# A change to a kernel

A Trainium2 kernel in raw Bass. Each change is traced through the code before it is run; then its result is given, and at the end why.

## The inputs

From the reference program:

~~~python
kernel_name = 'mk_adaln_ffn_d4_seqx_r8_c55d27'
~~~

The reference program's inputs, by name, type and shape:

~~~text
x: float32 [64, 32, 512]
itok_B_3_7: int32 [64]
itok_B_2_6: int32 [64]
itok_Bx16_0_63: int32 [64, 16]
itok_B_207_1644: int32 [64]
itok_B_0_30: int32 [64]
L0_cond_weight: float32 [8, 512, 512]
L0_ffn_gate_w: float32 [512, 8]
L0_ffn_up_w: float32 [512, 1024]
L0_ffn_down_w: float32 [1024, 512]
L0_ffn_fc1_w: float32 [512, 256]
L0_ffn_fc2_w: float32 [256, 512]
L0_ffn_expert_w: float32 [256, 256]
L0_ffn_ln_gamma: float32 [512]
L0_ffn_ln_beta: float32 [512]
L1_cond_W_gate: float32 [1376, 512]
L1_cond_W_up: float32 [1376, 512]
L1_cond_W_down: float32 [512, 1376]
L1_cond_A_gate: float32 [1, 16, 16, 512]
L1_cond_B_gate: float32 [1, 16, 1376, 16]
L1_cond_A_up: float32 [1, 16, 16, 512]
L1_cond_B_up: float32 [1, 16, 1376, 16]
L1_cond_A_down: float32 [1, 16, 16, 1376]
L1_cond_B_down: float32 [1, 16, 512, 16]
L1_ffn_W_base: float32 [512, 512]
L1_ffn_b_base: float32 [512]
L1_ffn_W_gate: float32 [8, 512]
L1_ffn_W_thr: float32 [1, 512]
L1_ffn_b_thr: float32 [1]
L1_ffn_A: float32 [8, 16, 512]
L1_ffn_B: float32 [8, 512, 16]
L2_cond_Wq: float32 [4096, 512]
L2_cond_Wk: float32 [1024, 512]
L2_cond_Wv: float32 [1024, 512]
L2_cond_Wo: float32 [512, 4096]
L2_cond_q_norm_w: float32 [128]
L2_cond_k_norm_w: float32 [128]
L2_cond_k_cache: float32 [64, 32, 8, 128]
L2_cond_v_cache: float32 [64, 32, 8, 128]
L2_ffn_W_base: float32 [512, 512]
L2_ffn_b_base: float32 [512]
L2_ffn_W_router: float32 [8, 512]
L2_ffn_A: float32 [8, 16, 512]
L2_ffn_B: float32 [8, 512, 16]
L3_cond_weights: float32 [32, 32, 32]
L3_ffn_W: float32 [512, 512]
L3_ffn_bias: float32 [512]
L3_ffn_A: float32 [16, 16, 512]
L3_ffn_Bf: float32 [16, 512, 16]
L3_ffn_coeffs: float32 [16]
L3_ffn_scales: float32 [16]
~~~

## The kernel

This version passes the check below. Parts that the changes do not touch are left out, as marked.

~~~python
from contextlib import ExitStack
import itertools
import numpy as np
import concourse.bass as bass
from concourse import mybir
F32 = mybir.dt.float32
F32R = mybir.dt.float32r
I32 = mybir.dt.int32
U32 = mybir.dt.uint32
ALU = mybir.AluOpType
ACT = mybir.ActivationFunctionType
AX = mybir.AxisListType.X
P = 128
NT = 16
NB = 64
D = 512
FT = 11
SCALE = 1.0 / float(np.sqrt(128))
S_ = slice(None)
class Stage:
    def __init__(self, nc, name):
        self.nc, self.name = nc, name
        self.mem, self.marks = ExitStack(), ExitStack()
        self.sems = []
    def sb(self, name, shape, dt=F32):
        return self.mem.enter_context(self.nc.sbuf_tensor(f"{self.name}_{name}", shape, dt))
    def ps(self, name, shape):
        return self.mem.enter_context(self.nc.psum_tensor(f"{self.name}_{name}", shape, F32))
    def pair(self, name, shape):
        return self.sb(name + "H", shape, F32R), self.sb(name + "L", shape, F32R)
    def sem(self, name):
        s = self.marks.enter_context(self.nc.semaphore(f"{self.name}_{name}"))
        self.sems.append(s)
        return s
    def slots(self, name, n, shape, dt=F32, each=1, sems=None, bufs=None):
        return Slots(self, name, n, shape, dt, each, sems, bufs)
    def const(self, name, shape, dt=F32):
        return self.sb(name, shape, dt), self.sem(name)
    def clear(self, sp):
        for s in self.sems:
            sp.sem_clear(s)
class Slots:
    def __init__(self, st, name, n, shape, dt, each, sems, bufs):
        self.n, self.each = n, each
        self.bufs = bufs or [st.sb(f"{name}{i}", shape, dt) for i in range(n)]
        self.sems = sems or [st.sem(f"{name}{i}") for i in range(n)]
    def __getitem__(self, k):
        return self.bufs[k % self.n]
    def sem(self, k):
        return self.sems[k % self.n]
    def at(self, k, part=None):
        return 16 * (self.each * (k // self.n) + (part or self.each))
    def landed(self, k, part=None):
        return self.sem(k), self.at(k, part)
class Chain:
    def __init__(self, sem):
        self.sem, self.n = sem, 0
    def mark(self):
        self.n += 1
        return self.sem, 1
    def last(self):
        return self.sem, self.n
class Weights:
    def __init__(self, st, n, cols, tiles, name="stage", pooled=True, own=0, bufs=None, sems=None):
        self.tiles, self.pooled, self.own = tiles, pooled, own
        self.raw = st.slots(name, n, [P, cols], bufs=bufs, sems=sems)
# ... lines 67 to 86 left out
    def fetch(self, sp, k):
        if k >= self.raw.n:
            self.ready(sp, k - self.raw.n)
        sp.dma_start(self.view(k), self.tiles[k][2]).then_inc(self.raw.sem(k), 16)
# ... lines 91 to 94 left out
        h, l, _ = self.tiles[k]
        e.wait_ge(self.hi, k + 1)
        e.tensor_tensor(l, self.view(k), h.bitcast(F32), ALU.subtract).then_inc(self.lo_g if self.by_pool(k) else self.lo_v, 1)
class Front:
    def __init__(self, st, src, ident, ahead, dst, banks, sems=None, name="front", first=0, bufs=None):
        self.src, self.ident, self.dst, self.first = src, ident, dst, first
        self.nat = st.slots(name + "_nat", ahead, [P, D], sems=sems, bufs=bufs)
        self.ps = [b[:, :].rearrange("p (a n) -> p a n", a=4) for b in banks]
        self.turned, self.hi, self.lo = st.sem(name + "_turned"), st.sem(name + "_hi"), st.sem(name + "_lo")
    def fetch(self, sp, t):
        z = t - self.first
# ... lines 106 to 116 stand in the diff
        if z >= 2:
            pe.wait_ge(self.lo, z - 1)
        for k in range(4):
            i = pe.transpose(self.ps[t % 2][:, k, :], self.nat[z][:, k * P:(k + 1) * P], self.ident[:, :])
        i.then_inc(self.turned, 1)
    def high(self, act, t):
        act.wait_ge(self.turned, t - self.first + 1)
# ... lines 124 to 137 left out
    for _ in range(n):
# ... lines 139 to 141 left out
def fetch_base(sp, S, A, kind, k):
    sp.dma_start(S["quarters"][k].rearrange("p (a n) -> p a n", a=1), rows_of(A[f"base{kind}"], k, 1)).then_inc(S["base_in"][kind][k], 16)
def rows_of(ap, k0, kn):
    return ap.rearrange("(k p) o -> p k o", p=P)[:, k0:k0 + kn, :]
def row_bc(ap, n):
    return ap.rearrange("(a n) -> a n", a=1).broadcast_to([P, n])
def l0_cond(nc, A, S):
    st = Stage(nc, "l0c")
    NG = NB // 4 + 6
    NL = 4 * NG
    xs = st.sb("xs", [P, 4, 2048])
    W = st.pair("w", [P, 4, 8, D])
    NX = 9
    xm = [st.pair(f"xm{i}", [P, 4, P]) for i in range(NX)]
    room = S["stage"][0]
    y = st.slots("y", 2, None, bufs=S["quarters"][0:2])
    idr, idr_in = st.const("idr", [NB, NB], I32)
    idc, idc_in = st.const("idc", [NB, 1], I32)
    iota, iota_in = room[0:NB, 9, 0:NL], st.sem("iota")
# ... lines 161 to 171 stand in the diff
    w_hi, w_lo = st.sem("w_hi"), st.sem("w_lo")
    step, placed, tab_mm, tabled = (st.sem(n) for n in ("step", "placed", "tab_mm", "tabled"))
    x_hi, x_lo, mm, copied = st.sem("x_hi"), st.sem("x_lo"), st.sem("mm"), st.sem("copied")
    ident, ident_in = S["ident"]
    early = [S["ring"][:, 1024 * k:1024 * k + 1024] for k in range(3)]
# ... lines 177 to 180 left out
    with nc.Block() as block:
        @block.sync
        def _(sp):
            def matrices(qs):
                for q in qs:
                    k, a = q // 4, 2 * (q % 4)
                    sp.dma_start(w_tile(W[1], q).bitcast(F32),
                                 A["w0t"][a:a + 2, k * P:(k + 1) * P, :].rearrange("a p n -> p a n")).then_inc(w_in[q], 16)
            matrices(range(4))
# ... lines 190 to 210 stand in the diff
            def high(s):
                if s >= NG:
                    return
                if s >= NX:
                    act.wait_ge(mm, s - NX + 1)
                if s % 2 == 0:
                    act.reg_load(r[0:min(8, NL - 4 * s)], src[0:1, 4 * s:min(4 * s + 8, NL)])
                for j in range(4):
                    v = act.snap(r[4 * (s % 2) + j], min_val=0, max_val=NB - 1)
                    act.activation(lane(xm[s % NX][0], j), xs[:, :, bass.ds(v * 32, 32)], ACT.Copy).then_inc(x_hi, 1)
# ... lines 221 to 225 left out
            act.wait_ge(tabled, 1)
# ... lines 227 to 234 left out
            for k in range(3):
                act.wait_ge(S["up_in"][k], 16)
                act.activation(S["up_high"][:, k, :], early[k], ACT.Copy).then_inc(S["up_hi"], 1)
        @block.vector
        def _(dve):
            r = [dve.alloc_register(f"dvelane{m}") for m in range(8)]
            steps = Chain(step)
            def low(s):
# ... lines 243 to 246 left out
                for j in range(4):
# ... lines 248 to 250 left out
                    dve.tensor_tensor(l, xs[:, :, bass.ds(v * 32, 32)], h.bitcast(F32), ALU.subtract).then_inc(x_lo, 1)
# ... lines 252 to 255 left out
            def evict(s):
# ... lines 257 to 259 left out
                dve.tensor_copy(y[s][:, :], banks[s % 8][:, :]).then_inc(copied, 1)
            for z in (idr_in, idc_in, iota_in, icol_in):
                dve.wait_ge(z, 16)
            dve.tensor_copy(row[:, 0:NB], idr[:, :]).then_inc(*steps.mark())
            dve.tensor_copy(val[:, 1:2], idc[:, :]).then_inc(*steps.mark())
            dve.wait_ge(*steps.last())
            dve.scalar_tensor_tensor(row[:, 0:NB], row[:, 0:NB], 64.0, iota[:, 0:NB], ALU.mult, ALU.add).then_inc(*steps.mark())
            dve.scalar_tensor_tensor(val[:, 3:4], val[:, 1:2], 64.0, icol[:, :], ALU.mult, ALU.add).then_inc(*steps.mark())
            dve.wait_ge(*steps.last())
            dve.tensor_scalar(row[:, 0:NB], row[:, 0:NB], val[:, 3:4], None, ALU.is_lt).then_inc(*steps.mark())
            dve.wait_ge(*steps.last())
            dve.reduce_sum(val[:, 4:5], row[:, 0:NB], AX).then_inc(*steps.mark())
            dve.wait_ge(*steps.last())
# ... lines 273 to 285 stand in the diff
                low(s)
            for k in range(1, 4):
                weights(k)
            low(8)
            for s in range(NG):
                evict(s)
                low(s + NX)
# ... lines 293 to 304 stand in the diff
                return [pe.snap(r[m], min_val=0, max_val=7) * D for m in range(n)]
            def group(s, k, passes, first=False, last=False):
                at = own[s % 8] + k * 8 * D
                for m in passes:
                    a, z = xm[s % NX][m == 1], W[m == 2]
                    i = pe.matmul(banks[s % 8][:, :], a[:, k, :], z[:, :, :, :].rearrange("p k a n -> p (k a n)")[:, bass.ds(at, D)],
                                  start=first and m == passes[0], stop=last and m == passes[-1])
# ... lines 312 to 318 left out
            for s in range(8):
                pe.wait_ge(x_lo, 4 * s + 4)
# ... lines 321 to 330 left out
            for s in range(8, NG):
                pe.wait_ge(x_lo, 4 * s + 4)
                pe.wait_ge(copied, s - 7)
# ... lines 334 to 341 left out
class Lead:
    def __init__(self, S, mem):
        def tile(name, shape, dt=F32R):
            return mem.enter_context(S["nc"].sbuf_tensor("lead_" + name, shape, dt))
# ... lines 346 to 348 left out
        self.up = [S["up_high"], tile("upL", [P, 4, 1024])]
        self.fc1 = [tile("fc1" + q, [P, 4, 256]) for q in "HL"]
        self.mix = tile("mix", [P, 3072])
        self.y0 = tile("y0", [P, 2 * 4 * D])
        self.ring = [ring[:, 1024 * i:1024 * i + 1024] for i in range(3)]
        self.rows = ring[:, 0:2 * FT * P].rearrange("p (m n) -> p m n", m=2)
        self.bm, self.ids = tile("bm", [P, 256], F32), tile("ids", [1, NB], I32)
        self.banks = [mem.enter_context(S["nc"].psum_tensor(f"bank{i}", [P, D], F32)) for i in range(8)]
# ... lines 357 to 362 left out
        self.nat = [self.mix[:, 2048 + 512 * i:2560 + 512 * i].bitcast(F32) for i in range(2)]
# ... lines 364 to 371 left out
def l0_ffn(nc, A, S, before):
    st = Stage(nc, "l0f")
    ident, ident_in = S["ident"]
    lead = S["lead"]
    up, fc1 = lead.up, lead.fc1
# ... lines 377 to 380 left out
    rows = st.sb("rows", [P, P])
# ... lines 382 to 387 left out
    bet, bet_in = st.const("bet", [P, D])
    def part(pair, name, k0, kn):
        return *sl(pair, S_, slice(k0, k0 + kn), S_), rows_of(A[name], k0, kn)
    w = Weights(st, 3, 1024, [part(up, "up", k, 1) for k in range(4)] +
                [part(ex, "exT", 0, 2), part(fc2, "fc2", 0, 2), part(fc1, "fc1", 0, 4),
                 (gw[:, :, 0:8], gw[:, :, 8:16], rows_of(A["gw"], 0, 4))] +
                [part(down, "down", 2 * k, 2) for k in range(4)], own=3, bufs=lead.ring, sems=S["up_in"])
    w.hi = S["up_hi"]
    front = Front(st, S["y0"], ident, 4, lambda t: sl(yT[t // 4 % 2], S_, S_, slice(t % 4 * P, (t % 4 + 1) * P)),
                  lead.banks[6:8], S["gather_in"])
    pw = lead.banks[0:6]
    halves = (slice(0, P), slice(P, 256))
    w2 = Weights(st, 2, D, [(*lead.base[f][m], A[n][f].rearrange("p (k n) -> p k n", k=4))
                            for f in (2, 3, 0, 1) for m, n in enumerate(("wgT", "wuT"))] +
                 [(lead.aw[:, 8 * m:8 * m + 4, h], lead.aw[:, 8 * m + 4:8 * m + 8, h], rows_of(A[n], 0, 4)[:, :, h])
                  for m, n in enumerate(("agT", "auT")) for h in halves], name="stage2", pooled=False, bufs=front.nat.bufs[2:4])
    tokens = Front(st, S["x1"], ident, 2, lambda t: sl(fc1, S_, S_, slice(t * P, (t + 1) * P)), lead.banks[6:8],
                   name="tokens", bufs=front.nat.bufs[0:2])
# ... lines 406 to 413 left out
        st.sem(n) for n in ("fc_mm", "lat_hi", "lat_lo", "gate_mm", "rows_set", "row_copied", "row_turned", "logit", "top", "pair_sum"))
# ... lines 415 to 418 left out
    before_y, y_uses = S["y0_stores"]
    def extra(m):
        return {1: range(4, 8), 2: (8,), 3: (9,), 4: (10,), 5: (11,)}.get(m, ())
# ... lines 422 to 444 left out
            pe.wait_ge(summed, 4 * cb + t + 1)
    def bank(cb, i):
        return pw[(22 * cb + i) % 6]
# ... lines 448 to 453 stand in the diff
                if tt < NT:
                    if tt >= 3:
                        sp.wait_ge(*xr.landed(tt - 3, 2))
                    sp.dma_start(xr[tt][:, :], A["x"][tt * P:(tt + 1) * P, :]).then_inc(xr.sem(tt), 16)
            def lead_in(tt):
                if tt == 9:
                    sp.wait_ge(front.turned, NT)
# ... lines 461 to 464 left out
                if tt == 10:
                    w.ready_to(sp, 11)
                    sp.wait_ge(ids1_in, 16)
                    r8 = [sp.alloc_register(f"rows{m}") for m in range(8)]
                    sp.reg_load(r8, lead.ids[0:1, 0:8])
                    for j in range(8):
                        stack_row(sp, A, lead.rows, S["rows_in"][0], r8, j)
                        if j % 2:
                            w2.fetch(sp, 2 + j // 2)
# ... lines 474 to 483 stand in the diff
            x_tile(1)
            sp.dma_start(lead.ids[:, :], A["ids1"].rearrange("(a n) -> a n", a=1)).then_inc(ids1_in, 16)
            sp.dma_start(lead.bm[:, :], A["bmask"]).then_inc(bm_in, 16)
# ... lines 487 to 492 stand in the diff
                    v = sp.snap(r[j], min_val=0, max_val=31)
                    sp.dma_start(wg[32 * j:32 * j + 32, tt, :],
                                 A["w3"][bass.ds(v, 1), :, :].rearrange("a p n -> (a p) n")).then_inc(wg_in, 16)
# ... lines 496 to 499 left out
                lead_in(tt)
            sp.wait_ge(bm_in, 16)
        @block.gpsimd
# ... lines 503 to 523 stand in the diff
                if tt == NT - 1:
                    continue
                pool.wait_ge(normed, tt + 1)
                pool.tensor_tensor(h[:, :], h[:, :], gam[:, :], ALU.mult).then_inc(scaled, 1)
                pool.wait_ge(scaled, tt + 1)
                pool.tensor_tensor(h[:, :], h[:, :], bet[:, :], ALU.add).then_inc(shifted, 1)
        @block.scalar
        def _(act):
# ... lines 532 to 534 left out
            for cb in range(4):
                for m in range(8):
# ... lines 537 to 545 left out
                    if cb == 0:
                        for k in extra(m):
                            w.high(act, k)
                        if m >= 6:
                            z = m - 6
                            act.wait_ge(ex_mm, z + 1)
                            act.activation(exf[0][:, z, :], front.ps[z][:, :, :].rearrange("p a n -> p (a n)"), ACT.Copy).then_inc(ex_hi, 1)
# ... lines 553 to 568 left out
                for t in range(4):
                    act.activation(rows[32 * t:32 * t + 16, :], bank(cb, 10)[0:16, t * P:(t + 1) * P], ACT.Copy).then_inc(row_copied, 1)
# ... lines 571 to 587 left out
        def _(dve):
            def lead_stack():
# ... lines 590 to 594 left out
                for j in range(8):
                    v = dve.snap(r[j], min_val=0, max_val=15)
                    dve.tensor_copy(lead.ast[:, :, 16 * j:16 * j + 16], lead.aw[:, :, bass.ds(v * 16, 16)]).then_inc(stacked, 1)
# ... lines 598 to 603 left out
            for cb in range(4):
                for m in range(8):
# ... lines 606 to 608 left out
                    dve.scalar_tensor_tensor(r, bank(cb, m)[:, :], 0.0, r, ALU.max, ALU.mult).then_inc(squared, 1)
                    dve.wait_ge(h_hi, i + 1)
                    low_part(dve, sl(hT, S_, m, S_), r).then_inc(h_lo, 1)
                    if cb == 0:
# ... lines 613 to 615 left out
                        if m >= 6:
                            z = m - 6
                            dve.wait_ge(ex_hi, z + 1)
                            low_part(dve, sl(exf, S_, z, S_), front.ps[z][:, :, :].rearrange("p a n -> p (a n)")).then_inc(ex_lo, 1)
# ... lines 620 to 635 left out
                for t in range(4):
# ... lines 637 to 654 left out
                    dve.scalar_tensor_tensor(h, bank(cb, 12 + 3 * t)[:, :], s[:, 8:9], h, ALU.mult, ALU.add).then_inc(summed, 1)
# ... lines 656 to 662 left out
                    dve.tensor_scalar(h, h, s[:, 16:17], s[:, 19:20], ALU.subtract, ALU.mult).then_inc(normed, 1)
                    if tt == NT - 1:
# ... lines 665 to 667 left out
                        dve.tensor_tensor(h, h, gam[:, :], ALU.mult).then_inc(scaled, 1)
# ... lines 669 to 674 left out
        def _(pe):
# ... lines 676 to 678 left out
            for cb in range(4):
                y = yT[cb % 2]
                pe.wait_ge(front.lo, 4 * cb + 4)
                if cb == 0:
                    w.ready_to(pe, 3)
                for m in range(8):
                    bank_free(pe, 22 * cb + m)
                    mm3(pe, bank(cb, m)[:, :], [(sl(up, S_, k, slice(m * P, (m + 1) * P)), sl(y, S_, k, S_)) for k in range(4)]).then_inc(up_mm, 1)
# ... lines 687 to 743 left out
def l1_up(nc, A, S, before):
    st = Stage(nc, "l1u")
    ident, _ = S["ident"]
    C, NC = 256, 8
    lead = S["lead"]
# ... lines 749 to 762 left out
                pooled=False, bufs=S["quarters"] + [st.sb("stage4", [P, D])])
    def base_at(f):
        return 2 * f - 8
    front = Front(st, S["x1"], ident, 2, lambda t: sl(xT[t // 2 % 2], S_, S_, slice(t % 2 * P, (t % 2 + 1) * P)),
# ... lines 767 to 769 left out
    steps = [(c, f) for c in range(NC) for f in range(FT)]
# ... lines 771 to 961 left out
def l1_down(nc, A, S, before):
    st = Stage(nc, "l1d")
# ... lines 964 to 981 left out
    w = Weights(st, 4, None, [t for z in zip(base_tiles, lora_tiles) for t in z] +
                [(*sl(ahead.gates, S_, slice(k, k + 2), S_), rows_of(A[ahead.src], k, 2)) for k in (0, 2)], pooled=False,
                bufs=S["quarters"][0:2] + [st.sb(f"stage{i}", [P, D]) for i in (2, 3)], sems=S["wd_in"])
    a_hi, a_lo, a_used = (st.sem(n) for n in ("a_hi", "a_lo", "a_used"))
    stacked, t_mm, masked, t_hi, t_lo = (st.sem(n) for n in ("stacked", "t_mm", "masked", "t_hi", "t_lo"))
    b_hi, b_lo, out_mm, copied, copied_v, last_in = (st.sem(n) for n in ("b_hi", "b_lo", "out_mm", "copied", "copied_v", "last_in"))
# ... lines 988 to 999 left out
    with nc.Block() as block:
# ... lines 1001 to 1011 left out
            def fetch(cb, ks):
                for k in ks:
                    i = FT * cb + k
                    if k == (0 if cb else 2):
                        for n in range(2 * FT * cb + 18, 2 * FT * cb + 22):
                            sp.wait_ge(*before_a.landed(n))
                    if i >= 4:
                        sp.wait_ge(a_lo, i - 3)
                    sp.dma_start(raw[i][:, :], S["act"][k * P:(k + 1) * P, cb * D:(cb + 1) * D]).then_inc(raw.sem(i), 16)
# ... lines 1021 to 1075 left out
        def _(act):
# ... lines 1077 to 1087 left out
            def rows(cb):
# ... lines 1089 to 1182 left out
        def _(pe):
# ... lines 1184 to 1191 left out
            def outer(cb):
                pe.wait_ge(t_lo, 2 * cb + 2)
                pe.wait_ge(b_lo, 2 * cb + 2)
                for n in range(4):
                    for q in range(2):
                        last = mm3(pe, bank(cb, n)[:, cs[q]], [(sl(bd[q], S_, slice(n * P, (n + 1) * P)), sl(td, S_, cs[q]))],
                                   start=False, stop=q == 1)
                    last.then_inc(out_mm, 1)
            for cb in range(4):
# ... lines 1201 to 1218 left out
                for k in range(FT):
                    for q in range(2):
                        last = inner(cb, q, k)
# ... lines 1222 to 1235 left out
        self.slots, self.last = slots, last
    def landed(self, n):
        return (self.last, 16) if n == NT - 1 else self.slots.landed(n)
class Rope:
    def __init__(self, st, A, S):
        self.A, self.out = A, S["tabs"]
        self.posi, self.posi_in = st.const("posi", [P, NT], I32)
        self.pcol, self.pcol_in = st.const("pcol", [P, 1])
# ... lines 1244 to 1249 left out
    def fetch(self, sp):
        sp.dma_start(self.posi[:, :], self.A["seqcol"]).then_inc(self.posi_in, 16)
        sp.dma_start(self.pcol[:, :], self.A["pcol"]).then_inc(self.pcol_in, 16)
        sp.dma_start(self.invf[:, :], self.A["invf"]).then_inc(self.invf_in, 16)
        for n, (w, w_in) in zip("qk", self.ws):
            sp.dma_start(w[:, :], row_bc(self.A[f"{n}norm"], P)).then_inc(w_in, 16)
# ... lines 1256 to 1304 left out
def token_parts(S):
    home = S["cache"][:, :, :, :].rearrange("p (t a) z n -> p t z a n", z=2, a=4)
# ... lines 1307 to 1309 left out
        self.A, self.x, self.ident = A, S["x2"], S["ident"][0]
        self.tabs, self.src, self.stores = S["rope"], S["tabs"], S["tabs_stores"]
# ... lines 1312 to 1316 left out
        self.nat = st.slots("x2nat", 2, [P, D])
        self.xT = token_parts(S)
        self.turned, self.hi, self.lo = st.sem("x2_turned"), st.sem("x2_hi"), st.sem("x2_lo")
    def fetch(self, sp):
        for i in (14, 15):
            sp.wait_ge(*self.stores.landed(i))
        for j, t in enumerate(self.tabs):
            for z in range(2):
                sp.dma_start(t[:, z, :, :].rearrange("p t d -> p (t d)"), self.src[j, z]).then_inc(self.come[j], 16)
# ... lines 1326 to 1364 left out
        self.src = f"gc{kind}"
# ... lines 1366 to 1372 left out
        self.A, self.w = A, w
# ... lines 1374 to 1379 left out
    def fetch(self, sp):
        sp.dma_start(self.jm[:, :], self.A["jmask"]).then_inc(self.jm_in, 16)
# ... lines 1382 to 1403 left out
class Fold:
    def __init__(self, st, A, S):
        self.A, self.src = A, S["x3"]
# ... lines 1407 to 1416 left out
        self.x_hi, self.x_lo = st.sem("x3_hi"), st.sem("x3_lo")
    def fetch(self, sp):
        A = self.A
        sp.dma_start(self.cf[:, :], A["coef"]).then_inc(self.cf_in, 16)
        sp.dma_start(self.sc[:, :], A["scal"]).then_inc(self.sc_in, 16)
        sp.dma_start(self.araw[:, :, :], rows_of(A["a3n"], 0, 2)).then_inc(self.a_in, 16)
        sp.dma_start(self.braw[:, :, :], rows_of(A["bt3"], 0, 2)).then_inc(self.b_in, 16)
# ... lines 1424 to 1484 left out
    def last(self, pe):
        pe.wait_ge(self.x_lo, 2)
        for t in range(2):
            pe.wait_ge(self.folded, 2 * t + 2)
            mix(pe, self.mixed[t], self.xh[t], self.sides, t)
def moe(nc, A, S, before, kind, Beside):
    st = Stage(nc, f"moe{kind}")
    beside = Beside(st, A, S)
    G = 10 if kind == 1 else 8
    src, dst = ("x1", "x2") if kind == 1 else ("x2", "x3")
    ident, _ = S["ident"]
    room = S["cache"][:, :, :, :].rearrange("p a z n -> p (a z n)")
# ... lines 1497 to 1517 left out
    w = Weights(st, 5, None, [(*sl(base, S_, slice(k, k + 1), S_), rows_of(A[f"base{kind}"], k, 1)) for k in range(4)] +
                [(*sl(bt, S_, S_, S_), A[f"bt{kind}"].unsqueeze(1))], pooled=False,
                bufs=S["quarters"] + [st.sb("stage4", [P, D])], sems=S["base_in"][kind])
# ... lines 1521 to 1528 left out
    turned, h_hi, h_lo, out_mm, biased, added = (st.sem(n) for n in ("turned", "h_hi", "h_lo", "out_mm", "biased", "added"))
# ... lines 1530 to 1534 left out
            def fetch(tt):
                if tt < NT:
                    if tt == 3 or tt % 4 == 0:
                        for n in range(tt // 4 * 4, tt // 4 * 4 + 4):
                            sp.wait_ge(*before_d.landed(n))
                    if tt >= 9:
                        sp.wait_ge(d_lo, tt - 8)
                    sp.dma_start(dr[tt - 3][:, :, :], rows_of(S["d"], 0, 4)[:, :, tt * P:(tt + 1) * P]).then_inc(dr.sem(tt - 3), 16)
# ... lines 1543 to 1765 left out
def l2_qkv(nc, A, S, before):
    st = Stage(nc, "l2q")
    ident, _ = S["ident"]
# ... lines 1769 to 1776 left out
    seqi, seq, tabx, pr, rows = S["lookup"]
# ... lines 1778 to 1782 left out
    nat = st.slots("nat", 2, [P, D])
# ... lines 1784 to 1792 left out
    half_set, x_turned, x_hi, x_lo = (st.sem(n) for n in ("half_set", "x_turned", "x_hi", "x_lo"))
    qkv_mm, q_copied, v_copied, squared, turned_by = (st.sem(n) for n in ("qkv_mm", "q_copied", "v_copied", "squared", "rotated"))
    summed, varied, rooted, cosed, joined, scaled = (st.sem(n) for n in ("summed", "varied", "rooted", "cosed", "joined", "scaled"))
    turned, o_hi, o_lo = (st.sem(n) for n in ("turned", "o_hi", "o_lo"))
    st0, st0_in = S["stage"]
    before_x = S["x2_stores"]
    steps = [(hg, tt) for hg in range(8) for tt in range(NT)]
# ... lines 1800 to 1881 left out
        def _(pool):
            for k in range(10, 16):
                pool.wait_ge(*before_x.landed(k))
            pool.memset(half[:, :], -0.5).then_inc(half_set, 1)
            pool.wait_ge(half_set, 1)
            for j in (1, 3):
                pool.wait_ge(tabs_in[j], 32)
            lo, hi = slice(0, 64), slice(64, P)
            for n, (hg, tt) in enumerate(steps):
                k = 4 * hg + 4 + finish.get(tt, -1)
                if hg < 7 and tt in finish and w.by_pool(k):
                    w.low(pool, k)
                q, r, f = qs[n % 2], rot[n % 2], r5[n % 3]
                pool.wait_ge(q_copied, n + 1)
                if n >= 2:
                    pool.wait_ge(joined, n - 1)
                for hs, sn in ((slice(0, 4), sin_q), (slice(4, 5), sin_k)):
                    for y, (a, z) in enumerate(((lo, hi), (hi, lo))):
                        pool.tensor_tensor(r[:, hs, a], q[:, hs, z], sn[:, y, tt, :].unsqueeze(1).broadcast_to([P, hs.stop - hs.start, 64]),
                                           ALU.mult).then_inc(turned_by, 1)
                pool.wait_ge(varied, n + 1)
                pool.tensor_tensor(f[:, 10:15], f[:, 5:10], half[:, :], ALU.pow).then_inc(rooted, 1)
# ... lines 1904 to 2080 left out
def l2_attn(nc, A, S, before):
    st = Stage(nc, "l2a")
# ... lines 2083 to 2088 left out
    ident, _ = S["ident"]
# ... lines 2090 to 2094 left out
    _, seq, _, _, rows = S["lookup"]
# ... lines 2096 to 2116 left out
    turned, new_turned, t_copied, new_copied, pv_mm, o_copied = (
        st.sem(n) for n in ("turned", "new_turned", "t_copied", "new_copied", "pv_mm", "o_copied"))
# ... lines 2119 to 2173 left out
            def fetch(g):
                half, b = divmod(g, NB)
                if b % 4 == 0:
                    if g:
                        sp.wait_ge(keyed, g)
                    sp.dma_start(kn0.rearrange("p h z x -> p h (z x)").bitcast(F32), S["kn"][half, b // 4]).then_inc(kr.sem(g // 4), 16)
                if g >= 2:
                    sp.wait_ge(score_mm, 4 * (g - 1))
                sp.dma_start(Qr[g][:, :, :, :].rearrange("p h z x -> p h (z x)").bitcast(F32), S["qT"][half, b]).then_inc(Qr.sem(g), 16)
# ... lines 2183 to 2429 left out
        self.ao, self.sems = S["ao"], sems
        self.bufs = [S["nc"].alloc_sbuf_tensor_at(f"part{i}", [P, 4096], F32, offset=S["cache_at"] + 16384 * i)[:, :] for i in range(4)]
# ... lines 2432 to 2435 left out
        self.number = {k: q for q, k in enumerate(self.keys)}
    def fetch(self, sp, q):
        p, h, n = self.keys[q]
        c = (1, 0, 5, 3, 4, 2, 6)[p]
        sp.dma_start(self.bufs[q % 4].rearrange("p (k x) -> p k x", k=8),
                     self.ao[h, 8 * n:8 * n + 8, :, c].rearrange("k p j x -> p k (j x)")).then_inc(self.sems[q % 4], 16)
    def landed(self, q):
        return self.sems[q % 4], 16 * (q // 4 + 1)
# ... lines 2444 to 2447 left out
        self.sems = sems
    def landed(self, i):
        cb, m = divmod(i, 4)
        return self.sems[m // 2][cb // 2], 16
def l2_out(nc, A, S, before):
    st = Stage(nc, "l2o")
    o = [st.sb(f"o{h}", [P, 2, 2, 16, 2, 32]) for h in (1, 0)][::-1]
    ident, _ = S["ident"]
    ahead, parts = S["ahead"], S["parts"]
    st0 = S["stage"][0]
    w = Weights(st, 2, None, [(*ahead.gates, rows_of(A[ahead.src], 0, 4))], pooled=False,
                bufs=[st0[:, 8 * i:8 * i + 8, :].rearrange("p a n -> p (a n)") for i in range(2)])
    blocks = Blocks(st, A, S, w)
    head = nc.alloc_sbuf_tensor_at("wr_head", [P, 3072], F32, offset=S["head_at"])
    early = st0[:, :, :].rearrange("p (k a) n -> p k (a n)", k=8)
# ... lines 2463 to 2472 left out
        st.sem(n) for n in ("x_copied", "y_copied", "x_added", "y_added", "joined", "finished"))
# ... lines 2474 to 2479 left out
    steps = []
# ... lines 2481 to 2498 left out
        p, k, _ = steps[s]
# ... lines 2500 to 2514 left out
    def banks(n):
# ... lines 2516 to 2526 left out
    with nc.Block() as block:
# ... lines 2528 to 2594 left out
        def _(pool):
            combine(pool, uses - 1)
            for s, (p, k, ns) in enumerate(steps):
                if sums_of[p]:
                    r = raw_of(s)
                    pool.wait_ge(raw_in[(s - 8) % NA], landings[s])
                    if p == 2:
                        pool.tensor_tensor(r[:, 0, :], r[:, 0, :], r[:, 1, :], ALU.add).then_inc(raw_summed, 1)
                        pool.wait_ge(raw_summed, sums_at[s] + 1)
                        pool.tensor_tensor(r[:, 0, :], r[:, 0, :], r[:, 2, :], ALU.subtract).then_inc(raw_summed, 1)
                    if p == 3:
                        pool.tensor_tensor(r[:, 0, :], r[:, 0, :], r[:, 1, :], ALU.add).then_inc(raw_summed, 1)
                    if p == 4:
                        pool.tensor_tensor(r[:, 0, :], r[:, 1, :], r[:, 0, :], ALU.subtract).then_inc(raw_summed, 1)
                    if p == 5:
                        pool.tensor_tensor(r[:, 0, :], r[:, 0, :], r[:, 1, :], ALU.subtract).then_inc(raw_summed, 1)
# ... lines 2611 to 2647 left out
        def _(dve):
            def low(s):
                if s < N:
# ... lines 2651 to 2653 left out
                    for z, n in enumerate(ns):
                        t = tile_at[s] + z
                        dve.wait_ge(b_hi, t + 1)
                        low_part(dve, [y[:, :].rearrange("p (b s) -> p b s", s=32) for y in bp[t % 6]],
                                 parts.tile(parts.number[p, k // 8, n], k % 8)).then_inc(b_lo, 1)
# ... lines 2659 to 2703 left out
        def _(pe):
            keep_busy(pe, Y[3][:, 0:P], ident[:, :], 14)
            for s, (p, k, ns) in enumerate(steps):
                pe.wait_ge(w_lo, s + 1)
                for z, n in enumerate(ns):
                    t = tile_at[s] + z
                    pe.wait_ge(b_lo, t + 1)
                    for m in range(2):
                        if k == 0:
                            at = 2 * n + m + 1
                            if p == 2:
                                pe.wait_ge(x_copied, at)
                            if p == 3:
                                pe.wait_ge(y_added, at)
                            if p == 4:
                                pe.wait_ge(x_added, at)
                            if p == 5:
                                pe.wait_ge(y_copied, at)
                            if p == 6:
                                pe.wait_ge(x_added, 4 + at)
                        i = mm3(pe, chain[p][2 * n + m][:, :], [(sl(wp[s % 4], S_, slice(m * P, m * P + P)), sl(bp[t % 6], S_, S_))],
                                start=k == 0, stop=k == 15)
                i.then_inc(out_mm, 1)
# ... lines 2727 to 2730 left out
def l3(nc, A, S, before):
    st = Stage(nc, "l3")
# ... lines 2733 to 2739 left out
    x_hi, x_lo, biased, c_mm, c_half, c_sum, c_hi, c_lo, out_mm, added = (
        st.sem(n) for n in ("x_hi", "x_lo", "biased", "c_mm", "c_half", "c_sum", "c_hi", "c_lo", "out_mm", "added"))
    before_x = S["x3_stores"]
    with nc.Block() as block:
        @block.sync
        def _(sp):
            def tokens(tt):
                if NF <= tt < NT:
                    if tt >= NX:
                        sp.wait_ge(*xn.landed(tt - NX, 2))
                    sp.wait_ge(*before_x.landed(tt))
                    sp.dma_start(xn[tt][:, :], S["x3"][tt * P:(tt + 1) * P, :]).then_inc(xn.sem(tt), 16)
            tokens(3)
            sp.dma_start(bias[:, :], row_bc(A["b3"], D)).then_inc(bias_in, 16)
            for tt in range(4, 6):
                tokens(tt)
            for tt in range(NT):
                tokens(tt + 6)
                sp.wait_ge(added, tt + 1)
                sp.dma_start(S["x4"][tt * P:(tt + 1) * P, :], xn[tt][:, :]).then_inc(xn.sem(tt), 16)
                if tt == NT - 5:
                    before.clear(sp)
            for tt in range(NT - NX, NT):
                sp.wait_ge(*xn.landed(tt, 2))
        @block.gpsimd
        def _(pool):
            pool.wait_ge(bias_in, 16)
            for tt in range(NT):
                if tt >= NF:
                    pool.wait_ge(x_lo, tt - NF + 1)
                pool.tensor_tensor(xn[tt][:, :], xn[tt][:, :], bias[:, :], ALU.add).then_inc(biased, 1)
# ... lines 2771 to 2802 left out
        def _(dve):
            def tokens(tt):
                if tt < NT:
                    dve.wait_ge(x_hi, tt - NF + 1)
                    low_part(dve, sl(xh[tt % 4], S_, S_), xn[tt][:, :]).then_inc(x_lo, 1)
            def total(tt):
                if tt < NT:
                    dve.wait_ge(c_half, tt + 1)
                    dve.tensor_tensor(cs[tt % 3][:, :, :], cs[tt % 3][:, :, :], halves_of(pc[tt % 3])[0], ALU.add).then_inc(c_sum, 1)
            def mixed(tt):
                if tt < NT:
                    dve.wait_ge(c_hi, tt + 1)
                    low_part(dve, sl(cT[tt % 3], S_, S_, S_), cs[tt % 3][:, :, :]).then_inc(c_lo, 1)
            total(0)
            total(1)
            mixed(0)
            mixed(1)
            tokens(3)
            total(2)
            for tt in range(NT):
                mixed(tt + 2)
                tokens(tt + 4)
                dve.wait_ge(out_mm, tt + 1)
                dve.wait_ge(biased, tt + 1)
                dve.tensor_tensor(xn[tt][:, :], xn[tt][:, :], po[tt % 2][:, :], ALU.add).then_inc(added, 1)
                total(tt + 3)
        @block.tensor
        def _(pe):
            def mixed(tt):
                if tt < NT:
                    if tt >= NF:
                        pe.wait_ge(x_lo, tt - NF + 1)
                    if tt >= 3:
                        pe.wait_ge(c_sum, tt - 2)
                    mix(pe, pc[tt % 3], xh[tt % 4], sides, tt).then_inc(c_mm, 1)
            mixed(2)
            for tt in range(NT):
                if tt >= 2:
                    pe.wait_ge(added, tt - 1)
                pe.wait_ge(c_lo, tt + 1)
                mm3(pe, po[tt % 2][:, :], [(sl(cT[tt % 3], S_, k, S_), sl(base, S_, k, S_)) for k in range(4)]).then_inc(out_mm, 1)
                mixed(tt + 3)
    st.mem.close()
    before.marks.close()
    st.marks.close()
# ... lines 2848 to 2854 stand in the diff
    S["kn"] = dram("s_kn", (2, NT, P, 4, 2 * P))
    S["tabs"] = dram("s_tabs", (4, 2, P, 1024))
    S["vn"] = dram("s_vn", (2048, 1024))
    S["wo_sum"] = dram("s_wo_sum", (16, P, 256))
    S["ao"] = dram("s_ao", (2, NB // 4, P, 7, 2, 256))
    S["x4"] = out
    for n in ("x1", "x2", "x3"):
        S[n] = dram("s_" + n, (2048, D))
    outer = ExitStack()
    with outer:
# ... lines 2865 to 2871 stand in the diff
        S["quarters"] = [S["stage"][0][:, 4 * i:4 * i + 4, :].rearrange("p a n -> p (a n)") for i in range(4)]
        S["wd_in"], S["act_in"] = ([outer.enter_context(nc.semaphore(f"s_{n}{i}")) for i in range(4)] for n in ("wd", "act"))
        S["wo_in"] = outer.enter_context(nc.semaphore("s_wo"))
        S["base_in"] = {kind: [outer.enter_context(nc.semaphore(f"s_base{kind}{i}")) for i in range(5)] for kind in (1, 2)}
        S["up_in"] = [outer.enter_context(nc.semaphore(f"up_in{i}")) for i in range(3)]
        S["up_hi"] = outer.enter_context(nc.semaphore("up_hi"))
        S["ring"] = nc.alloc_sbuf_tensor_at("lead_ring", [P, 3072], F32, offset=nc.sbuf_base)
        S["up_high"] = nc.alloc_sbuf_tensor_at("lead_upH", [P, 4, 1024], F32R, offset=nc.sbuf_base + 12288)
        st = l0_cond(nc, A, S)
        with ExitStack() as early:
            S["nc"], S["rows_in"] = nc, [outer.enter_context(nc.semaphore(f"rows_in{i}")) for i in range(2)]
# ... lines 2883 to 2888 left out
        st = l1_down(nc, A, S, st)
        S["cache_at"] = nc.sbuf_base
        S["cache"] = stage.enter_context(nc.sbuf_tensor("cache", [P, NB, 2, P], F32R))
        S["lookup"] = [stage.enter_context(nc.sbuf_tensor(n, shape, dt)) for n, shape, dt in (
# ... lines 2893 to 2895 left out
        S["iota"] = (nc.alloc_sbuf_tensor_at("keypos", [P, 17 * 32], F32, offset=S["head_at"] + 8192), outer.enter_context(nc.semaphore("s_iota")))
        S["keyed"] = outer.enter_context(nc.semaphore("s_keyed"))
        for i, n in enumerate(("q0", "kn0")):
            S[n] = (S["head"][:, 1024 * i:1024 * i + 1024].rearrange("p (h z x) -> p h z x", h=4, z=2),
                    outer.enter_context(nc.semaphore(f"s_{n}")))
        with ExitStack() as mid:
            S["rope"] = [mid.enter_context(nc.sbuf_tensor(n, [P, 2, NT, 64], F32)) for n in ("cosq", "sinq", "cosk", "sink")]
            S["wq_raw"] = [mid.enter_context(nc.sbuf_tensor(f"wqraw{i}", [P, 768], F32)) for i in range(3)]
            S["wq_in"] = [outer.enter_context(nc.semaphore(f"wq_in{i}")) for i in range(3)]
            S["wq_marks"] = [outer.enter_context(nc.semaphore(f"wq_{n}")) for n in ("hi", "lo")]
            st = moe(nc, A, S, st, 1, Tables)
            st = l2_qkv(nc, A, S, st)
        S["parts"] = Parts(S, [outer.enter_context(nc.semaphore(f"parts_in{i}")) for i in range(4)])
        st = l2_attn(nc, A, S, st)
        S["ahead"] = Ahead(S["keys"][:, :, :, :].rearrange("p a z n -> p (a z n)"), 2)
        with stage, ExitStack() as mid:
# ... lines 2912 to 2914 left out
            room = S["cache"][:, :, :, :].rearrange("p a z n -> p (a z n)")
# ... lines 2916 to 2918 left out
            S["xn"] = Slots(None, "xn", 8, None, None, 2, [outer.enter_context(nc.semaphore(f"s_xn{i}")) for i in range(8)],
                            [mid.enter_context(nc.sbuf_tensor(f"xn{i}", [P, D], F32)) for i in range(8)])
# ... lines 2921 to 2923 left out
def kernel(**inputs):
# ... lines 2925 to 2937 left out
    padc = lambda a: np.pad(a, ((0, 0), (0, FT * P - a.shape[1])))
    padr = lambda a: np.pad(a, ((0, FT * P - a.shape[0]), (0, 0)))
    up_ = {n: inputs["L1_cond_" + n] for n in ("W_gate", "W_up", "W_down", "A_gate", "B_gate", "A_up", "B_up", "A_down", "B_down")}
    catB = lambda a: a.transpose(0, 2, 1).reshape(-1, a.shape[1])
# ... lines 2942 to 2949 stand in the diff
        "wgT": tiled(padc(up_["W_gate"].T)), "wuT": tiled(padc(up_["W_up"].T)), "wdT": c(padr(up_["W_down"].T)),
        "agT": c(up_["A_gate"][0].reshape(256, D).T), "auT": c(up_["A_up"][0].reshape(256, D).T),
        "adT": c(padr(up_["A_down"][0].reshape(256, -1).T)),
        "bgT": c(padc(catB(up_["B_gate"][0]))), "buT": c(padc(catB(up_["B_up"][0]))), "bdT": c(catB(up_["B_down"][0])),
        "base1": c(inputs["L1_ffn_W_base"].T), "b1": c(inputs["L1_ffn_b_base"]), "bthr": c(inputs["L1_ffn_b_thr"]),
        "gc1": c(np.concatenate([inputs["L1_ffn_W_gate"].T, inputs["L1_ffn_W_thr"].T, z1,
# ... lines 2956 to 2990 left out
    A = {n: nc.dram_tensor("in_" + n, a.shape, mybir.dt.from_np(a.dtype), kind="ExternalInput").ap()
         for n, a in arrays.items()}
# ... lines 2993 to 2996 left out
~~~

## The check

Each version is built for the chip and then run in the instruction-level simulator with its race detector on. The run must end, and the outputs must be finite and agree with the reference within bounds. A version can fail by a data race, a semaphore race, a deadlock, NaN or inf, wrong values, a read of memory that it has not written, or a refusal by the build. The simulator fills memory that was never written with NaN and refuses most reads of bytes that still belong to an earlier tile.

## Change 1, to the kernel above

~~~diff
--- before.py
+++ after.py
@@ -106,11 +106,6 @@
         if z >= self.nat.n:
             sp.wait_ge(self.turned, z - self.nat.n + 1)
         sp.dma_start(self.nat[z][:, :], self.src[t * P:(t + 1) * P, :]).then_inc(self.nat.sem(z), 16)
-    def gather(self, pool, t, rows):
-        if t >= self.nat.n:
-            pool.wait_ge(self.turned, t - self.nat.n + 1)
-        pool.indirect_dma_start(self.nat[t][:, :], None, self.src,
-                                bass.IndirectOffsetOnAxis(ap=rows[:, t:t + 1], axis=0)).then_inc(self.nat.sem(t), 16)
     def turn(self, pe, t):
         z = t - self.first
         pe.wait_ge(*self.nat.landed(z))
@@ -161,11 +156,11 @@
     icol, icol_in = st.const("icol", [NB, 1])
     row = room[0:NB, 8, 0:NL]
     val = st.sb("val", [NB, 8])
-    m4, m4_in = room[0:NB, 10, :], st.sem("m4")
-    m16, m16_in = st.const("m16", [NB, NT])
+    m4, m4_in = room[0:NB, 12:16, :], st.sem("m4")
+    home, spare, spare_in = room[:, 11, 0:NG], room[:, 11, 64:64 + NG], st.sem("spare_in")
     pcol, pcol_in = st.const("pcol", [P, 1])
     src, mat = (st.sb(n, [1, NL], I32) for n in ("src", "mat"))
-    lanes = S["lanes"]
+    rows = st.sb("rows", [P, NG], I32)
     banks = [st.ps(f"ps{i}", [P, D]) for i in range(8)]
     x_in = [st.sem(f"x_in{k}") for k in range(4)]
     w_in = [st.sem(f"w_in{q}") for q in range(16)]
@@ -190,21 +185,23 @@
             for k in range(4):
                 sp.dma_start(xs[:, k, :], A["xT"][k * P:(k + 1) * P, :]).then_inc(x_in[k], 16)
             matrices(range(4, 16))
+            sp.wait_ge(x_lo, 4 * NG)
+            for k in range(3):
+                sp.dma_start(early[k].unsqueeze(1), rows_of(A["up"], k, 1)).then_inc(S["up_in"][k], 16)
+        @block.gpsimd
+        def _(pool):
+            pool.wait_ge(tabled, 3)
             for s in range(NG):
-                sp.wait_ge(copied, s + 1)
-                sp.dma_start(S["y0"][s * P:(s + 1) * P, :], y[s][:, :]).then_inc(y.sem(s), 16)
-                if s == NG - 7:
-                    sp.wait_ge(x_lo, 4 * NG)
-                    for k in range(3):
-                        sp.dma_start(early[k].unsqueeze(1), rows_of(A["up"], k, 1)).then_inc(S["up_in"][k], 16)
+                pool.wait_ge(copied, s + 1)
+                pool.indirect_dma_start(S["y0"], bass.IndirectOffsetOnAxis(ap=rows[:, s:s + 1], axis=0),
+                                        y[s][:, :], None).then_inc(y.sem(s), 16)
         @block.scalar
         def _(act):
             act.dma_start(idr[:, :], A["ids0"].rearrange("(a n) -> a n", a=1).broadcast_to([NB, NB])).then_inc(idr_in, 16)
             act.dma_start(idc[:, :], A["ids0"].rearrange("(n a) -> n a", a=1)).then_inc(idc_in, 16)
             act.dma_start(iota[:, :], A["iota544"][0:NB, 0:NL]).then_inc(iota_in, 16)
             act.dma_start(icol[:, :], A["icol"][0:NB, :]).then_inc(icol_in, 16)
-            act.dma_start(m4[:, :], A["m4"]).then_inc(m4_in, 16)
-            act.dma_start(m16[:, :], A["m16"]).then_inc(m16_in, 16)
+            act.dma_start(m4[:, :, :], A["m4"].rearrange("n (j p) -> n j p", j=4)).then_inc(m4_in, 16)
             act.dma_start(pcol[:, :], A["pcol"]).then_inc(pcol_in, 16)
             act.dma_start(ident[:, :], A["ident"]).then_inc(ident_in, 16)
             r = [act.alloc_register(f"actlane{m}") for m in range(8)]
@@ -273,13 +270,17 @@
             dve.scalar_tensor_tensor(val[:, 5:6], val[:, 1:2], 3.0, val[:, 4:5], ALU.mult, ALU.add).then_inc(*steps.mark())
             dve.wait_ge(*steps.last())
             dve.tensor_scalar(row[:, :], iota[:, :], val[:, 5:6], None, ALU.is_equal).then_inc(placed, 1)
-            dve.wait_ge(m4_in, 16)
-            dve.tensor_scalar(m4[:, :], m4[:, :], val[:, 5:6], None, ALU.mult).then_inc(placed, 1)
             dve.wait_ge(tab_mm, 1)
             dve.tensor_copy(src[:, :], banks[7][0:1, 0:NL]).then_inc(tabled, 1)
             dve.reduce_max(mat[:, 0:NG], banks[7][0:1, P:P + NL].rearrange("p (s j) -> p s j", j=4), AX).then_inc(tabled, 1)
+            number = banks[7][:, 256:256 + NG]
+            dve.wait_ge(spare_in, 16)
+            dve.scalar_tensor_tensor(home, number, 0.0, spare, ALU.is_equal, ALU.mult).then_inc(*steps.mark())
+            dve.wait_ge(*steps.last())
+            dve.scalar_tensor_tensor(home, number, -1.0, home, ALU.add, ALU.add).then_inc(*steps.mark())
+            dve.wait_ge(*steps.last())
             dve.wait_ge(pcol_in, 16)
-            dve.tensor_scalar(lanes[:, :], banks[7][:, 256:256 + NT], 32.0, pcol[:, 0:1], ALU.mult, ALU.add).then_inc(tabled, 1)
+            dve.tensor_scalar(rows[:, :], home, 32.0, pcol[:, 0:1], ALU.mult, ALU.add).then_inc(tabled, 1)
             weights(0)
             dve.wait_ge(tabled, 1)
             for s in range(8):
@@ -293,12 +294,14 @@
         @block.tensor
         def _(pe):
             r = [pe.alloc_register(f"l0id{m}") for m in range(8)]
-            pe.wait_ge(placed, 2)
+            pe.wait_ge(placed, 1)
             pe.wait_ge(icol_in, 16)
-            pe.wait_ge(m16_in, 16)
             pe.matmul(banks[7][:, 0:NL], icol[:, 0:1].broadcast_to([NB, P]), row[:, :], start=True, stop=True)
             pe.matmul(banks[7][:, P:P + NL], val[:, 1:2].broadcast_to([NB, P]), row[:, :], start=True, stop=True)
-            pe.matmul(banks[7][:, 256:256 + NT], m4[:, :], m16[:, :], start=True, stop=True).then_inc(tab_mm, 1)
+            pe.wait_ge(m4_in, 16)
+            for j in range(4):
+                i = pe.matmul(banks[7][:, 256:256 + NG], m4[:, j, :], row.rearrange("n (s j) -> n j s", j=4)[:, j, :], start=j == 0, stop=j == 3)
+            i.then_inc(tab_mm, 1)
             pe.wait_ge(tabled, 3)
             def matrices(s0, n):
                 pe.reg_load(r[0:n], mat[0:1, s0:s0 + n])
@@ -448,6 +451,10 @@
     with nc.Block() as block:
         @block.sync
         def _(sp):
+            for k in range(y_uses - 2, y_uses):
+                sp.wait_ge(*before_y.landed(k))
+            for t in range(4):
+                front.fetch(sp, t)
             w.fetch(sp, 3)
             sp.dma_start(subj[:, :], A["ids3"].rearrange("(a n) -> a n", a=1)).then_inc(subj_in, 16)
             def x_tile(tt):
@@ -474,10 +481,11 @@
                 if tt == 11:
                     for k in range(6, 12):
                         w2.fetch(sp, k)
-            sp.wait_ge(*front.nat.landed(3))
-            for m in range(8):
-                for k in extra(m):
-                    w.fetch(sp, k)
+            w.fetch(sp, 4)
+            for t in range(4, 8):
+                front.fetch(sp, t)
+            for k in range(5, 12):
+                w.fetch(sp, k)
             sp.dma_start(gam[:, :], row_bc(A["gamma"], D)).then_inc(gam_in, 16)
             sp.dma_start(bet[:, :], row_bc(A["beta"], D)).then_inc(bet_in, 16)
             x_tile(0)
@@ -487,6 +495,9 @@
             sp.wait_ge(subj_in, 16)
             r = [sp.alloc_register(f"subj{m}") for m in range(4)]
             for tt in range(NT):
+                if tt in (0, 4):
+                    for t in range(8 + tt, 12 + tt):
+                        front.fetch(sp, t)
                 x_tile(tt + 2)
                 sp.reg_load(r, subj[0:1, 4 * tt:4 * tt + 4])
                 for j in range(4):
@@ -503,21 +514,12 @@
         def _(pool):
             pool.memset(half[:, 0:1], -0.5).then_inc(half_set, 1)
             pool.memset(rows[:, :], 0.0).then_inc(rows_set, 1)
-            for k in range(y_uses - 2, y_uses):
-                pool.wait_ge(*before_y.landed(k))
-            for t in range(4):
-                front.gather(pool, t, S["lanes"])
-            for t in range(4, 8):
-                front.gather(pool, t, S["lanes"])
             for k in (5, 8, 11):
                 w.low(pool, k)
             pool.wait_ge(half_set, 1)
             pool.wait_ge(gam_in, 16)
             pool.wait_ge(bet_in, 16)
             for tt in range(NT):
-                if tt in (0, 4):
-                    for t in range(8 + tt, 12 + tt):
-                        front.gather(pool, t, S["lanes"])
                 s, h = sm[tt % 8], sh[tt % 2]
                 pool.wait_ge(varied, tt + 1)
                 pool.tensor_tensor(s[:, 19:20], s[:, 18:19], half[:, 0:1], ALU.pow).then_inc(rooted, 1)
@@ -2848,7 +2850,7 @@
 def build(nc, A, out):
     def dram(name, shape, dt=F32):
         return nc.dram_tensor(name, shape, dt, kind="Internal").ap()
-    S = {"y0": dram("s_y0", (P * (NB // 4 + 6), D))}
+    S = {"y0": dram("s_y0", (32 * (2 * NB + 24), D))}
     S["act"] = dram("s_act", (FT * P, 2048))
     S["d"] = dram("s_d", (D, 2048))
     S["qT"] = dram("s_qT", (2, NB, P, 4, 2 * P))
@@ -2865,7 +2867,6 @@
         S["wg"] = (outer.enter_context(nc.sbuf_tensor("wg", [P, NT, 32], F32)), outer.enter_context(nc.semaphore("wgs")))
         S["gather_in"] = [outer.enter_context(nc.semaphore(f"gather_in{i}")) for i in range(4)]
         S["values_in"] = [outer.enter_context(nc.semaphore(f"values_in{i}")) for i in range(2)]
-        S["lanes"] = outer.enter_context(nc.sbuf_tensor("lanes", [P, NT], I32))
         S["ident"] = (outer.enter_context(nc.sbuf_tensor("ident", [P, P], F32)), outer.enter_context(nc.semaphore("s_ident")))
         S["stage"] = (outer.enter_context(nc.sbuf_tensor("stage", [P, 16, P], F32)),
                       [outer.enter_context(nc.semaphore(f"s_stage{i}")) for i in range(4)])
@@ -2942,8 +2943,9 @@
     z1 = np.zeros((D, 1), np.float32)
     tiled = lambda a: c(a.reshape(4, P, FT, P).transpose(2, 1, 0, 3).reshape(FT, P, D))
     arrays.update({
-        "m4": (np.arange(NB)[:, None] % 4 == np.arange(P)[None, :] // 32).astype(np.float32),
-        "m16": (np.arange(NB)[:, None] // 4 == np.arange(NT)[None, :]).astype(np.float32),
+        "m4": ((np.arange(NB)[:, None, None] + 1) * (np.arange(4)[None, :, None] == np.arange(P)[None, None, :] // 32))
+        .astype(np.float32).reshape(NB, 4 * P),
+        "spare": (65 + 4 * np.arange(NB // 4 + 6)[None, :] + np.arange(P)[:, None] // 32).astype(np.float32),
         "ids1": c(inputs["itok_B_2_6"]),
         "bmask": np.where(np.arange(P)[:, None] // 16 == np.arange(256)[None, :] // 32, 0.5, 0.0).astype(np.float32),
         "iota8": c(np.broadcast_to(np.arange(8, dtype=np.float32), (P, 8))),
~~~

### Trace

1. The diff, hunk by hunk.
 - `Front.gather`, the indirect load on Pool, is removed.
 - `l0_cond` tiles: `m4` becomes `room[0:NB, 12:16, :]`. `home` and `spare` are views of `room[:, 11, ...]` with the new semaphore `spare_in`. `m16` and `lanes` go, and `rows` [P, NG] int32 comes.
 - Sync, Pool and Scalar streams of `l0_cond`: the y0 store moves to a Pool scatter, the `m4` load gets a 3-D shape, and the `m16` load goes.
 - Vector: the `m4` scaling goes; a wait on `spare_in`, two ops on `home` and the computation of `rows` come.
 - Tensor: `placed` is awaited at 1, and four matmuls go into `banks[7][:, 256:278]`.
 - `l0_ffn` sync: `front.fetch` replaces the gathers and the place of the weight fetches among the other instructions changes. Pool loses its waits on `before_y` and its gathers.
 - `build`: `y0` gets 32 * 152 = 4864 rows, and `S["lanes"]` goes.
 - `kernel`: `m4` is 64 x 512, `m16` goes, and the array `spare` [128, 22] comes.

2. Constants. NB = 64, so NG = 64 // 4 + 6 = 22 and NL = 88. `room` is `S["stage"][0]`, [128, 16, 128]. `y` uses `S["quarters"][0:2]`, which are rows 0 to 7. `row` is row 8, `iota` row 9, `home` row 11 columns 0 to 21, `spare` row 11 columns 64 to 85, and `m4` rows 12 to 15. Do any overlap? No: every range is distinct, and the old `m4` at row 10 is left unused.

3. The `m4` load. The destination is [64, 4, 128], and the source is [64, 512] rearranged as `n (j p) -> n j p`, the same shape. It increments `m4_in` by 16, and PE now performs `pe.wait_ge(m4_in, 16)` before the four matmuls. Vector no longer modifies `m4`, so one wait on the load is enough.

4. The matmul group. `row.rearrange("n (s j) -> n j s", j=4)[:, j, :]` is [64, 22] at step 4, and the stationary `m4[:, j, :]` is [64, 128]. The output is [128, 22] at columns 256 to 277 of bank 7. Does `start` at j = 0 harm the two earlier results in that bank? The Trainium skill's PSUM page says the flag clears bits over the bank and not data, and columns 0 to 87 and 128 to 215 are already finished groups. j = 1..3 then add to the columns that j = 0 set. The result at partition p, column s is n + 1 when user n sits at place 4s + p // 32, and 0 when the place is empty. `placed` is now incremented once, by the `is_equal` op, and awaited at 1, so that count closes. The removed op was the only second increment.

5. The intended table. An occupied lane gives n + 1 - 1 = n. An empty lane gives 0 - 1 + (65 + 4s + p // 32) = 64 + 4s + p // 32. At s = 21 and p = 127 that is 151, and 151 * 32 + 31 = 4863, inside 4864 rows if `pcol` is p modulo 32, as the old `lanes` formula also needed. Occupied and empty lanes map to distinct rows, so no index repeats within one scatter. The arithmetic holds if `spare` holds its data.

6. Who writes `spare`? The reading line is `dve.scalar_tensor_tensor(home, number, 0.0, spare, ALU.is_equal, ALU.mult)`, guarded by `dve.wait_ge(spare_in, 16)`. A load from `A["spare"]` with `.then_inc(spare_in, 16)` is needed.
 - Scalar's list after the change is `idr`, `idc`, `iota`, `icol`, `m4`, `pcol`, `ident`, and then `r = [act.alloc_register...`. No `spare`.
 - Sync runs `matrices(range(4))`, the four `xs` loads, `matrices(range(4, 16))`, `sp.wait_ge(x_lo, 4 * NG)` and the three `up` loads. No `spare`.
 - The Pool block is new and printed whole: one wait on `tabled`, then the scatter loop. No `spare`.

7. Could a left-out line hold the load? Left-out lines are the same before and after. The names `spare` and `spare_in` are first bound in this diff, and `"spare"` first enters `arrays` here. The hunk offsets also agree: after the Sync/Scalar hunk the shift is -3, and the next hunk starts 273 to 270; it adds 4, and the next starts 293 to 294. No added line is hidden between them. The `arrays` entry becomes only an ExternalInput DRAM tensor through the `A = {...}` comprehension, which moves nothing to SBUF. `spare_in` therefore stays 0.

8. Following the Vector queue. It passes `idr_in`, `idc_in`, `iota_in` and `icol_in`, forms `val[:, 5:6]`, and writes `row` with `placed` = 1. PE runs six matmuls and raises `tab_mm` to 1. Vector writes `src` and `mat`, so `tabled` = 2. It then stops at `dve.wait_ge(spare_in, 16)` with the value 0. The third increment of `tabled`, on the `rows` op, lies behind that wait.

9. The others. PE stops at `pe.wait_ge(tabled, 3)` with value 2. Pool stops at `pool.wait_ge(tabled, 3)`. Scalar passes `act.wait_ge(tabled, 1)` and can do the first `high` steps, but `high(9)` needs `mm` >= 1, which PE's product groups, behind its stop, would give. Sync stops at `sp.wait_ge(x_lo, 88)`, since `low` runs on Vector. No stream can raise `spare_in`, so the block never ends on any schedule.

10. Does anything fail before that? The two `scalar_tensor_tensor` ops take one tensor from PSUM and one from SBUF, which fits the limit of one PSUM tensor input. The scatter is on GpSimd, where indirect DMA belongs, with both sides fp32 and SBUF to DRAM. The reads of bank 7 come after `tab_mm`. No illegal operand or earlier unordered access appears in the printed lines.

11. The remaining places, briefly. In the scatter, `pool.wait_ge(copied, s + 1)` covers the write of `y[s]`, and `y.sem(s)` still gets 16 each time. In `l0_ffn`, Sync takes over the two `before_y` waits ahead of `front.fetch(sp, 0)`. `y_uses - 2` and `y_uses - 1` are the last uses of both slots. With four buffers, `front.fetch` for t = 4 waits `turned` >= 1. Sync first issues the fetches of weights 3 and 4, the fourth needed weight tile being `up` part 3, so PE's `w.ready_to(pe, 3)` does not depend on the later front fetches. The fetch of t = 8 at `tt == 0` waits `turned` >= 5. `Front.fetch` subtracts `first` = 0. None of this is reached.

12. Weighing. The table arithmetic, tile placement and DRAM size hold. The one certain fault is the wait on `spare_in`, a semaphore that no instruction increments: Vector stops with `tabled` at 2, and PE, Pool and Sync stop behind it. The wait also keeps the unwritten `spare` bytes from ever being read, so the first failure should be a hang and not an uninitialised read.

Verdict before the run: it deadlocks (chance of passing: 2 in 100).

### Result

The version deadlocked.

~~~text
DeadlockException: Deadlock detected!
simulate(): machine quiescent with 7 timeline(s) still parked — deadlock:
  Core 0: DVE is stuck at I-1060 (TensorScalarPtr, kernel.py:278): l0c_spare_in (Sem142) is 0 and must be >= 16. Nothing found on this core adds to it under that name.
  Core 0: SP is stuck at I-75 (DMACopy, kernel.py:190): l0c_x_lo (Sem171) is 0 and must be >= 88. DVE I-1079 (TensorTensor, kernel.py:248) would add 1, but comes 11 instructions after I-1060, where DVE is stuck; 87 more instructions would add to it.
  Core 0: PL is stuck at I-81 (EventSemaphore, just before kernel.py:196): l0c_tabled (Sem169) is 2 and must be >= 3. DVE I-1065 (TensorScalarPtr, kernel.py:283) would add 1, but comes 3 instructions after I-1060, where DVE is stuck.
  Core 0: ACT is stuck at I-78025 (FusedRegOps, just before kernel.py:217): l0c_mm (Sem172) is 0 and must be >= 1. PE I-2470 (Matmult, kernel.py:313) would add 1, but comes 188 instructions after I-2066, where PE is stuck; 21 more instructions would add to it.
  Core 0: PE is stuck at I-2066 (TensorLoad, kernel.py:307): l0c_tabled (Sem169) is 2 and must be >= 3. DVE I-1065 (TensorScalarPtr, kernel.py:283) would add 1, but comes 3 instructions after I-1060, where DVE is stuck.
~~~

## Trying a fix

Step 6 of the trace already found this fault: `l0c_spare_in` stays at 0 against 16 because no queue loads `A["spare"]`, so DVE holds `l0c_tabled` at 2. The missing load belongs in Scalar's list beside `m4`, where the other table inputs are issued before any wait.

~~~diff
--- before.py
+++ after.py
@@ -203,4 +203,5 @@
             act.dma_start(icol[:, :], A["icol"][0:NB, :]).then_inc(icol_in, 16)
             act.dma_start(m4[:, :, :], A["m4"].rearrange("n (j p) -> n j p", j=4)).then_inc(m4_in, 16)
+            act.dma_start(spare, A["spare"]).then_inc(spare_in, 16)
             act.dma_start(pcol[:, :], A["pcol"]).then_inc(pcol_in, 16)
             act.dma_start(ident[:, :], A["ident"]).then_inc(ident_in, 16)
~~~

The load fills all 128 x 22 elements of `spare` and raises `spare_in` to 16, so DVE can write `rows` and raise `tabled` to 3. Its columns 64 to 85 of row 11 overlap no other named tile, and it takes no new space. What remains is what the hang hid: the Pool scatter into `y0`, its stores in flight together, and the new order of fetches in `l0_ffn`. The printed waits there look complete, so a pass is likely. Chance of passing: 88 in 100.

The patched version stopped with an error in the simulator.

~~~text
RuntimeError: Attempt to update semaphore #136 l1d_copied_v but it's being used by a software dma
~~~

### A second try, on top of the first

The hang of the first try is gone; a fault that it hid now shows. The message says that semaphore #136, as `l1d_copied_v`, is updated while a software DMA still owns it. The trace's error named `l0c_spare_in` as Sem142; counting back over `m4`, `icol`, `iota`, `idc` and `idr`, #136 was the second semaphore of `y`. Change 1 moved the stores of `y` from Sync to Pool's `indirect_dma_start`, yet left them on semaphores of the stage, which are released and handed out again. The removed Pool gathers used `gather_in`, held by `outer`. This repair gives the scatter semaphores that are never reissued. Two of `gather_in` serve `y`, starting at 0; `front`, now fed by Sync, keeps the other two and takes two of its own stage, so their counts stay apart.

~~~diff
--- before.py
+++ after.py
@@ -150,5 +150,5 @@
     xm = [st.pair(f"xm{i}", [P, 4, P]) for i in range(NX)]
     room = S["stage"][0]
-    y = st.slots("y", 2, None, bufs=S["quarters"][0:2])
+    y = st.slots("y", 2, None, bufs=S["quarters"][0:2], sems=S["gather_in"][0:2])
     idr, idr_in = st.const("idr", [NB, NB], I32)
     idc, idc_in = st.const("idc", [NB, 1], I32)
@@ -399,5 +399,5 @@
     w.hi = S["up_hi"]
     front = Front(st, S["y0"], ident, 4, lambda t: sl(yT[t // 4 % 2], S_, S_, slice(t % 4 * P, (t % 4 + 1) * P)),
-                  lead.banks[6:8], S["gather_in"])
+                  lead.banks[6:8], S["gather_in"][2:4] + [st.sem(f"front_nat{i}") for i in range(2)])
     pw = lead.banks[0:6]
     halves = (slice(0, P), slice(P, 256))
~~~

Both slots of `y` now sit on semaphores that live as long as `outer`, so no later stage can receive one that Pool's DMA used. The waits count the same values, and `front` starts all four of its semaphores at 0. `l0_cond` holds two semaphores fewer and `l0_ffn` two more, so only the overlap of `l0_ffn` with `l1_up` grows, by two. The risks are that total and a left-out line that likewise uses `gather_in`. Chance of passing: 86 in 100.

The patched version passed the check.

The load for `spare` let the run leave `l0_cond`. The last run confirms the cure, not run on a chip. It tested both semaphore edits together, so the split of `front` is not proven needed by itself. Nothing of the change is given up. "The trace's error named" is wrong: Sem142 stands in the first result's message. The forecast that "only the overlap of `l0_ffn` with `l1_up` grows" rests on left-out lines that close the stages.

## Why change 1 failed

A wait for at least 16 needs an increment, and the program has none: that rule comes from the code and the first message. Before the change no `spare` view or wait existed, and Scalar issued every load that Vector awaited on its way to `tabled`. Deleting the wait alone would leave the multiplication by `spare` without data.

The second rule comes from the simulator's refusal: a semaphore that software DMAs have used was refused when the later stage updated it as `l1d_copied_v`. Further software DMAs may update it, as the scatters of one slot of `y` do. The Trainium skill's DMA page likewise asks for a semaphore dedicated to DMA. Before the change Sync stored `y`, which is no software DMA, and Pool's gathers sat on `gather_in`, which `outer` holds.

On a chip the missing load would hang too (not run); the Trainium skill's page on debugging hangs names unsatisfiable semaphore waits as a cause. What the reissued semaphore would do there was not run.

The trace in hindsight. Step 6 decided the deadlock, and step 7 closed the escape through left-out lines with hunk offsets that recount correctly (273 to 270, then 293 to 294). The first result confirms the stops of steps 8 and 9; the increment of `mm` is attached in left-out lines behind the printed `pe.matmul` of `group`.

Step 11 checked the counts of `y.sem(s)` but not who may use those semaphores after the stage releases them. That was the second fault, and it showed only once the load was in. Step 11's value of `y_uses` rests on left-out lines, and step 5's `pcol` on contents that are not printed; the patched version passed with both as they are.

To carry over. When a change adds an input array, an on-chip view and a semaphore for it, find the load that joins the three and increments the semaphore, on a queue that can reach it while the wait still stands. The array entry and the semaphore's creation move no bytes. When a transfer moves to Pool's queue, check also how long its semaphore is held and who receives it next.
